# A change to a kernel

A Trainium2 kernel in raw Bass. Each change is traced through the code before it is run; then its result is given, and at the end why.

## The inputs

From the reference program:

~~~python
kernel_name = 'mk_adaln_ffn_d2_seqx_r8_a4c9dd'
~~~

The reference program's inputs, by name, type and shape:

~~~text
x: float32 [128, 32, 512]
itok_B_78_3631: int32 [128]
itok_B_3_7: int32 [128]
L0_cond_log_dt: float32 [32]
L0_cond_C: float32 [32, 64, 2]
L0_cond_log_A_real: float32 [32, 64]
L0_cond_A_imag: float32 [32, 64]
L0_cond_D: float32 [32]
L0_ffn_base_w: float32 [512, 512]
L0_ffn_base_b: float32 [512]
L0_ffn_A: float32 [64, 512]
L0_ffn_B: float32 [16, 512, 64]
L0_ffn_router_w: float32 [16, 512]
L1_cond_weight: float32 [8, 512, 512]
L1_ffn_weight: float32 [512, 512]
L1_ffn_bias: float32 [512]
L1_ffn_centroids: float32 [64, 512]
L1_ffn_assignments: int32 [512]
~~~

## The kernel

This version passes the check below. Parts that the changes do not touch are left out, as marked.

~~~python
import math
from contextlib import ExitStack
import concourse.bass as bass
from concourse import mybir
P = 128
B, H, L = 128, 32, 512
LB = L // P
NM = 64
E, R = 16, 64
NP = E * R // P
AR = R + E
IDS = 8
C = 64
GH = 4
NG = H // GH
# ... lines 16 to 24 stand in the diff
FA, FB = 16, 32
KPITCH = L + P
SCALING = 0.5
# ... lines 28 to 34 stand in the diff
I32 = mybir.dt.int32
U32 = mybir.dt.uint32
ALU = mybir.AluOpType
ACT = mybir.ActivationFunctionType
AX = mybir.AxisListType.X
def build(nc, x, lengths, adapter_ids, log_dt, ssm_c, log_a_real, a_imag, ssm_d, base_w, base_b,
          lora_a, lora_b, router_w, cond_w, ffn_w, ffn_bias, centroids, assignments, out):
    ctx = ExitStack()
    def sem(name):
        return ctx.enter_context(nc.semaphore(name))
    def alloc(stack, name, shape, dt=F32):
        return stack.enter_context(nc.sbuf_tensor(name, shape, dt))
    k_dram = nc.dram_tensor("k_rev", (2, H, KPITCH), F32, kind="Internal").ap()
    x1_dram = nc.dram_tensor("x1_sorted", (B * H, L), F32, kind="Internal").ap()
    with ctx:
        ident = alloc(ctx, "ident", [P, P])
        tile_id = alloc(ctx, "tile_adapter", [1, NTD], I32)
        tile_src = alloc(ctx, "tile_of_part", [1, NTD], I32)
        sort_row = alloc(ctx, "sorted_row", [P, NG], U32)
        sort_now = alloc(ctx, "sorted_row_of_group", [P, 1], U32)
        slot_off = alloc(ctx, "slot_threshold_added", [P, NTD])
        slot_row = alloc(ctx, "slot_out_row", [P, NTD], U32)
        w_id = alloc(ctx, "cond_w", [P, LB, L])
        onehot = alloc(ctx, "centroids_then_assignments", [C, L])[:, :]
        cent_raw = onehot
# ... lines 60 to 153 left out
        slot_v = carve(TB * NTD).rearrange("p (q t) -> p q t", q=TB)
        match = carve(TB * NTD).rearrange("p (q t) -> p q t", q=TB)
        h_less = carve(1)
        pad_add = carve(1)
        row_f = carve(NTD)
        row_pad = carve(NTD)
        l0.close()
        l1 = ExitStack()
        mwc = alloc(l1, "merged_w_and_c", [P, IDS, LB, 2, 2, HALF], F32R)
        fold = ExitStack()
        w_sp = [alloc(fold, f"cond_w_{m}", [P, LB, L], F32R) for m in ("hi", "lo")]
        wf = [alloc(fold, f"ffn_wT_and_centroidsT_{n}", [P, LB, 2, HALF], F32R) for n in ("hi", "lo")]
# ... lines 166 to 191 stand in the diff
        def bank(name):
            return ctx.enter_context(nc.psum_tensor(name, [P, 512], F32))
        accp = [ctx.enter_context(nc.psum_tensor(f"acc{j}", [P, 2, 512], F32)) for j in range(GH // 2)]
        acc = [accp[i // 2][:, i % 2, :] for i in range(GH)]
# ... lines 196 to 202 stand in the diff
        s_db = sem("d_and_base_b_loaded")
        s_w0l = sem("base_w_loaded")
        s_arl = sem("a_router_loaded")
        s_bl = sem("lora_b_loaded")
# ... lines 207 to 211 left out
        s_dn = sem("dve_layer1_chain")
# ... lines 213 to 266 left out
        m_ps = sem("merged_in_psum")
        m_hi = sem("merged_hi")
        m_lo = sem("merged_lo")
        s_l1l = sem("ffn_bias_loaded")
        s_asg = sem("assignments_loaded")
        s_l1c = sem("layer1_consts")
        xd_ps = sem("dots_x1T_in_psum")
# ... lines 274 to 279 stand in the diff
        dt_exp = sem("dots_exp_ready")
        cnt_ps = sem("hit_counts_in_psum")
        cs_rdy = sem("cluster_sel_ready")
        rs_ps = sem("row_sel_in_psum")
        s_rl = [sem(f"rows_loaded_{n}") for n in range(RB)]
        xe_ps = sem("x1T_in_psum")
        xe_hi = sem("x1T_hi")
        xe_lo = sem("x1T_lo")
# ... lines 288 to 296 stand in the diff
                return bw[part][:, k, :]
            if k < NP + LB:
                return w0[part][:, k - NP, :]
            if k < NWT:
                return arw[part][:, :, :]
            if k < NWT + LB:
                return wf[part][:, k - NWT, :, 0:L // 2]
            return wf[part][:, :, :, L // 2:HALF]
        def weight_in_psum(k, cols):
            src = acc[k % GH][:, 0:cols]
            if k == NWT - 1:
                return src.rearrange("p (k c) -> p k c", k=LB)
            if k < NWT:
                return src
# ... lines 311 to 316 stand in the diff
                self.others = {}
            def after(self, ins, other=None):
                if other is not None:
                    self.others[other.name] = self.others.get(other.name, 0) + 1
                    ins.then_inc(other, 1)
                    self.eng.wait_ge(other, self.others[other.name])
                    return
                self.n += 1
                ins.then_inc(self.s, 1)
                self.eng.wait_ge(self.s, self.base + self.n)
        def load_x(sp, n, i, g):
            sp.dma_start(xg[n][:, i, :], x[:, bass.ds(GH * g + i, 1), :].rearrange("b h l -> b (h l)")
                         ).then_inc(s_x[n][i], 16)
        hankel = bass.AP(k_dram.tensor, 0, [[1, P], [H * KPITCH, 2], [KPITCH, H], [1, L]])
        def load_hankel(sp, g, i):
            src = hankel[:, :, bass.ds(GH * g + i, 1), :].rearrange("p s h l -> p s (h l)")
            sp.dma_start(sk[i][:, :, :].bitcast(F32), src).then_inc(s_sk[i], 16)
        @block.sync
        def _(sp):
            def twice(t):
                return bass.AP(t.tensor, 0, [[NM, H], [0, 2], [1, NM]])
# ... lines 338 to 340 left out
            sp.dma_start(dt_bc, bass.AP(log_dt.tensor, 0, [[0, P], [1, H]])).then_inc(s_par, 16)
            sp.dma_start(len_i, bass.AP(lengths.tensor, 0, [[0, P], [1, B]])).then_inc(s_len, 16)
# ... lines 343 to 345 left out
            sp.dma_start(w_id[:, :, :], base_w.rearrange("(a p) l -> p a l", p=P)).then_inc(s_w0l, 16)
# ... lines 347 to 352 left out
            sp.dma_start(b0_bc[:, :], bass.AP(base_b.tensor, 0, [[0, P], [1, L]])).then_inc(s_db, 16)
            sp.dma_start(ids_ri, bass.AP(adapter_ids.tensor, 0, [[0, P], [1, B]])).then_inc(s_ids, 16)
# ... lines 355 to 359 left out
            sp.dma_start(w_id[:, :, :], ffn_w.rearrange("(a p) o -> p a o", p=P)).then_inc(s_fwl, 16)
# ... lines 361 to 371 left out
            def load_block(e, k):
                cols = slice(P * k, P * k + P)
                src = cw[bass.ds(e, 1), :, :, cols].rearrange("e p a k -> p (e a) k")
                sp.dma_start(w_id[:, :, cols], src).then_inc(s_cwl[k], 16)
# ... lines 376 to 378 left out
            sp.dma_start(onehot.bitcast(I32), bass.AP(assignments.tensor, 0, [[0, C], [1, L]])).then_inc(s_asg, 16)
# ... lines 380 to 383 left out
            with sp.Fori(0, (NG - 2) // XB) as t:
# ... lines 385 to 391 left out
            with sp.Fori(0, IDS - 1) as e:
# ... lines 393 to 396 left out
                sp.wait_ge(x1_st[n], 16 * len(range(n, NG, XB)))
            sp.wait_ge(t_rdy, 5)
            x1_tiles = x1_dram.rearrange("(t p) l -> t p l", p=P)
            def load_rows(t, dst, s):
# ... lines 401 to 429 stand in the diff
            return t.rearrange("p (h o) -> p h o", o=1).broadcast_to([P, H, n])
        def row(t, n):
            return t.rearrange("p (o b) -> p o b", o=1).broadcast_to([P, H, n])
# ... lines 433 to 439 stand in the diff
            chain.after(g.affine_select(out=ident[:, :], in_=ident[:, :], compare_op=ALU.not_equal, fill=1.0, base=0,
                            pattern=[[-1, P]], channel_multiplier=1), s_id)
            chain.after(g.memset(d_add, 0.0))
# ... lines 443 to 456 left out
            chain.after(g.iota(slot_v, [[1, TB], [TB, NTD]], base=0, channel_multiplier=0, **imprecise), s_sort)
# ... lines 458 to 472 left out
            for a in range(4):
                g.tensor_copy(w_rev[:, a, :].rearrange("p (k q) -> p k q", q=P),
                              w_id[:, a, :].rearrange("p (k q) -> p k q", q=P)[:, :, ::-1]).then_inc(s_rev, 1)
# ... lines 476 to 489 left out
            def x_bias(h, n, i):
                pool.wait_ge(u_ps, h + 1)
                g.tensor_tensor(xg[n][:, i, :], xg[n][:, i, :], b0_bc[:, :], ALU.add).then_inc(xb_rdy, 1)
# ... lines 493 to 497 left out
            last_row = pool.to_reg(B * H - 1)
# ... lines 499 to 503 left out
            def sorted_rows(gr):
                g.tensor_copy(sort_now[:, :], sort_row[:, bass.ds(gr, 1)]).then_inc(sn_rdy, 1)
            def scatter(gr, n, last):
# ... lines 507 to 510 left out
                g.indirect_dma_start(x1_groups, bass.IndirectOffsetOnAxis(ap=sort_now[:, 0:1], axis=0),
                                     xg[n][:, :, :].rearrange("p i l -> p (i l)"), None, bounds_check=last_group,
                                     oob_is_err=False).then_inc(x1_st[n], 16)
            def group(gr, n, stores):
                first, last = isinstance(gr, int) and gr == 0, isinstance(gr, int) and gr == NG - 1
                nxt = GH * gr + GH
                if not first:
                    scatter(gr - 1, (n - 1) % XB, False)
                if not last:
                    y_low(nxt, 0)
                g_low(gr, 0)
                g_low(gr, 1)
                for i in range(1, GH):
                    if not last:
                        y_low(nxt + i, i)
                    g_low(gr, i + 1)
                    if i == 1 and not first:
                        pool.wait_ge(x1_st[(n - 1) % XB], 16 * stores)
                        sorted_rows(gr)
                for i in range(GH - 1):
                    if not last:
                        x_bias(nxt + i, (n + 1) % XB, i)
                    g_low(gr, i + 5)
                if first:
# ... lines 535 to 537 left out
            with pool.Fori(0, (NG - 2) // XB) as t:
# ... lines 539 to 542 left out
            pool.wait_ge(t_rdy, 5)
            pool.wait_ge(m_ps, LB * IDS)
            g.memset(hitmax[:, :, :], 0.0).then_inc(s_l1c, 1)
# ... lines 546 to 574 stand in the diff
            act.wait_ge(s_par, 64)
            a.activation(S["dt"], dt_bc, ACT.Exp).then_inc(s_dt, 1)
            act.wait_ge(s_parT, 1)
            a.activation(S["ear"], par[:, 0, :], ACT.Exp).then_inc(s_dt, 1)
            act.wait_ge(s_t0, 1)
            a.activation(S["ea"], S["nal"], ACT.Exp, scale=-1.0).then_inc(s_mags, 1)
            a.activation(S["tnh"], S["nal"], ACT.Tanh, scale=-0.5).then_inc(s_mags, 1)
            act.wait_ge(s_mag, 2)
            a.activation(v_mag, v_mag, ACT.Exp, scale=-1.0).then_inc(s_mags, 1)
            a.activation(a_mag, a_mag, ACT.Exp, scale=-float(FB)).then_inc(s_mags, 1)
            act.wait_ge(s_t0, 2)
            a.activation(S["sn"], S["t0"], ACT.Sin, scale=TURN).then_inc(s_sin, 1)
            a.activation(S["sh"], S["t0"], ACT.Sin, scale=TURN / 2).then_inc(s_sin, 1)
            act.wait_ge(s_fr, 1)
            a.activation(a_ph, a_ph, ACT.Sin, scale=TURN).then_inc(s_sin, 1)
            act.wait_ge(s_fr, 2)
            a.activation(v_ph, v_ph, ACT.Sin, scale=TURN).then_inc(s_sin, 1)
            for k in range(NWT):
                act.wait_ge(s_wps, k + 1)
                cols = LB * AR if k == NWT - 1 else L
                a.activation(weight_out(k, 0), weight_in_psum(k, cols), ACT.Copy).then_inc(s_whi, 1)
            def layer1_weight_high(k):
# ... lines 597 to 599 left out
                a.activation(weight_out(NWT + k, 0), weight_in_psum(NWT + k, L if k < LB else LB * C), ACT.Copy
                             ).then_inc(s_whi, 1)
            def split_high(e, k):
# ... lines 603 to 605 left out
                else:
                    act.wait_ge(m_ps, LB * e + k - 3)
                a.activation(w_sp[0][:, :, P * k:P * k + P], w_id[:, :, P * k:P * k + P], ACT.Copy).then_inc(cw_hi, 1)
            def u_high(h, i, first=False):
# ... lines 610 to 612 left out
                a.activation(uT[i % 2][0][:, :, :], wb[0][:, :], ACT.Copy).then_inc(u_hi, 1)
            def y_high(h, i, first=False):
# ... lines 615 to 617 left out
                a.activation(yT[0][:, :, i, :], y32[i % 2][:, :, :], ACT.Copy).then_inc(y_hi, 1)
            def ar_evac(gr):
                act.wait_ge(ar_ps, gr + 1)
                a.activation(lgT[:, :], wb[0][R:AR, :], ACT.Copy).then_inc(ar_ev, 1)
                a.activation(res[0:R, :], wb[0][0:R, :], ACT.Copy).then_inc(ar_ev, 1)
            def g_high(gr, j):
# ... lines 624 to 626 left out
                a.activation(gT[j % 2][0][:, :], g32[j % 2][:, :], ACT.Copy).then_inc(g_hi, 1)
# ... lines 628 to 635 left out
            def group(gr, last):
                nxt = GH * gr + GH
# ... lines 638 to 641 left out
                a.activation(rex[:, :, :], rex[:, :, :], ACT.Exp).then_inc(r_exp, 1)
                if not last:
                    u_high(nxt, 0)
                    y_high(nxt, 0)
                    u_high(nxt + 1, 1)
                act.wait_ge(ct_ps, gr + 1)
                a.activation(cTs[:, :], bb[1][0:2 * E, :], ACT.Copy).then_inc(ct_sb, 1)
                g_high(gr, 0)
                g_high(gr, 1)
                for i in range(1, GH):
                    if not last:
                        y_high(nxt + i, i)
                        if i + 1 < GH:
                            u_high(nxt + i + 1, i + 1)
# ... lines 656 to 660 left out
            with act.Fori(0, NG - 1) as gr:
                group(gr, False)
            group(NG - 1, True)
            def x_high(t, n, ps, hi):
                act.wait_ge(ps, t + 1)
# ... lines 666 to 672 stand in the diff
                             accp[k % 2][:, :, 0:HALF], ACT.Copy).then_inc(m_hi, 1)
            for n in range(XB):
                act.wait_ge(x1_st[n], 16 * len(range(n, NG, XB)))
            with act.Fori(0, IDS - 1) as e:
                for k in range(LB):
                    merged_high(e, k)
# ... lines 679 to 712 stand in the diff
                for half in range(2):
                    v.tensor_copy(modes[:, 2 + q, NM * half:NM * half + NM], c_raw[:, :, q]).then_inc(s_stk, 1)
            dve.wait_ge(s_len, 16)
            chain.after(v.tensor_copy(len_f, len_i))
            dve.wait_ge(s_cst, 6)
            for k in range(LB):
                chain.after(v.tensor_scalar(mask[:, k, :], len_f, pos[:, k:k + 1], None, ALU.is_gt))
            dve.wait_ge(s_parP, 1)
            v.tensor_copy(par, bb[0][:, 0:4 * H].rearrange("p (q h) -> p q h", q=4)).then_inc(s_parT, 1)
            dve.wait_ge(s_parT, 1)
            dve.wait_ge(s_dt, 2)
            def tt(o, x0, x1, op):
                chain.after(v.tensor_tensor(S.get(o, o) if isinstance(o, str) else o,
                                            S[x0] if isinstance(x0, str) else x0,
                                            S[x1] if isinstance(x1, str) else x1, op))
            def ts(o, x0, s0, s1, op0, op1):
                chain.after(v.tensor_scalar(S[o] if isinstance(o, str) else o,
                                            S[x0] if isinstance(x0, str) else x0, s0, s1, op0, op1))
# ... lines 731 to 735 left out
            ts("tr", "tu", MAGIC, MAGIC, ALU.add, ALU.subtract)
# ... lines 737 to 775 left out
            for half, (f1, s1, f2, s2) in enumerate((("cr", 2.0, "ci", -2.0), ("ci", -2.0, "cr", -2.0))):
                rows = slice(NM * half, NM * half + NM)
# ... lines 778 to 785 left out
            v.tensor_tensor(a_ph[:, 0, :, :], a_ph[:, 0, :, :], a_ph[:, 1, :, :], ALU.add).then_inc(s_uv, 1)
# ... lines 787 to 802 left out
            def before(t, of):
# ... lines 804 to 836 left out
            def sort_places():
# ... lines 838 to 845 left out
                v.tensor_scalar(sort_row[:, :], g_iota, place[:, 5:6], None, ALU.add).then_inc(t_rdy, 1)
# ... lines 847 to 854 left out
            def sort_tables():
                dve.wait_ge(t_tab, 1)
                slot1 = wb[1][:, 0:NTD]
                v.tensor_scalar(slot_off[:, :], slot1, 0.5, 1e30, ALU.is_lt, ALU.mult).then_inc(t_rdy, 1)
                chain.after(v.tensor_scalar(row_f, slot1, float(H), h_less, ALU.mult, ALU.add))
                chain.after(v.tensor_scalar(row_pad, slot1, 0.5, pad_add, ALU.is_lt, ALU.mult))
                v.tensor_tensor(slot_row[:, :], row_f, row_pad, ALU.add).then_inc(t_rdy, 1)
                v.tensor_copy(tile_id[:, :], wb[1][0:1, 64:64 + NTD]).then_inc(t_rdy, 1)
                v.tensor_copy(tile_src[:, :], wb[1][0:1, 128:128 + NTD]).then_inc(t_rdy, 1)
# ... lines 864 to 873 left out
            def gated(gr, j):
# ... lines 875 to 877 left out
                v.tensor_tensor(g32[j % 2][:, :], bb[j % 2][:, :], res[:, :], ALU.mult).then_inc(g_mul, 1)
            def routing(gr):
                ch = Chain(dve, s_rt, ROUTE * gr)
# ... lines 881 to 925 left out
            def group(gr, n, last, first=False):
                nxt = GH * gr + GH
# ... lines 928 to 939 left out
                for i in range(1, GH):
                    if not last:
                        y_mask(nxt + i, i)
                        if i + 1 < GH:
                            u_low(nxt + i + 1, i + 1)
                    gated(gr, i + 1)
                    if first:
                        (sort_one_hot, sort_starts, sort_parts)[i - 1]()
                for j in range(GH + 1, NP):
                    gated(gr, j)
                    if first and j > GH + 1:
                        (sort_places, sort_slots)[j - GH - 2]()
                for i in range(GH):
                    dve.wait_ge(a_done, GH * gr + i + 1)
                    dve.wait_ge(xb_rdy, GH * gr + i + 1)
                    v.tensor_tensor(xg[n][:, i, :], acc[i][:, :], xg[n][:, i, :], ALU.add).then_inc(x1_rdy, 1)
                if first:
                    sort_tables()
            group(0, 0, False, True)
            with dve.Fori(0, (NG - 2) // XB) as t:
# ... lines 960 to 962 left out
            def x_low(t, n, hi, lo):
                dve.wait_ge(hi, t + 1)
                v.tensor_tensor(xts[n][1][:, :, :], wb[n][:, :].rearrange("p (k b) -> p k b", k=LB),
# ... lines 966 to 998 stand in the diff
                                accp[k % 2][:, :, 0:HALF],
                                mwc[:, bass.ds(e, 1), k, 0, :, :].rearrange("p e h c -> p (e h) c").bitcast(F32),
                                ALU.subtract).then_inc(m_lo, 1)
            with dve.Fori(0, IDS - 1) as e:
# ... lines 1003 to 1007 left out
            dve.wait_ge(s_l1c, 3)
            dve.wait_ge(t_rdy, 5)
            dve.wait_ge(s_asg, 16)
# ... lines 1011 to 1059 stand in the diff
            pe.wait_ge(s_id, 1)
            pe.wait_ge(s_stk, 4)
            for q in range(4):
                last = nc.tensor.transpose(bb[0][:, H * q:H * q + H], modes[:, q, :], ident[0:H, 0:H])
            last.then_inc(s_parP, 1)
            def weight(k):
                if k >= GH:
                    pe.wait_ge(s_wlo, k - GH + 1)
                bank = acc[k % GH]
# ... lines 1069 to 1071 left out
                elif k < NP + LB:
# ... lines 1073 to 1075 left out
                elif k < NWT:
                    pe.wait_ge(s_rev, 5)
                    src = [(ar_rev[:, P * a:P * a + P], AR * a) for a in range(LB)]
                elif k < NWT + LB:
                    a0 = k - NWT
                    pe.wait_ge(s_fwl, 32)
                    src = [(w_id[:, a, P * a0:P * a0 + P], P * a) for a in range(4)]
                else:
                    src = [(cent_raw[:, P * a:P * a + P], C * a) for a in range(LB)]
                for s, at in src:
                    rows, cols = s.shape[0], s.shape[1]
# ... lines 1087 to 1104 left out
            def y_conv(h, i, loads):
                pe.wait_ge(u_lo, h + 1)
                pe.wait_ge(s_sk[i], 16 * loads)
# ... lines 1108 to 1114 left out
            def ar_project(gr):
                pe.wait_ge(y_lo, GH * gr + GH)
                steps = [(a, b, k) for a, b in ((0, 0), (1, 0), (0, 1)) for k in range(LB)]
# ... lines 1118 to 1136 left out
            def gates(gr, j):
                if j >= 2:
                    pe.wait_ge(g_mul, NP * gr + j - 1)
                mm(bb[j % 2][:, :], sel[:, j, :], cTs[:, :], start=True, stop=True).then_inc(bc_ps, 1)
# ... lines 1141 to 1175 left out
            def group(gr, n, last, loads, first=False):
                nxt, n2 = GH * gr + GH, (n + 1) % XB
# ... lines 1178 to 1193 left out
                for i in range(1, GH):
                    if not last:
                        pe.wait_ge(y_ms, nxt + i)
# ... lines 1197 to 1211 left out
            with pe.Fori(0, (NG - 2) // XB) as t:
# ... lines 1213 to 1215 left out
            def transpose_rows(src, bank):
                for k in range(LB):
                    last = nc.tensor.transpose(wb[bank][:, P * k:P * k + P], src[:, P * k:P * k + P], ident[:, :])
                return last
            def merge(e, k):
                pe.wait_ge(cw_lo, LB * e + k + 1)
                if isinstance(e, int) and e == 0 and k < 2:
                    pe.wait_ge(x1_rdy, GH * NG + 2 * k + 2)
                else:
                    pe.wait_ge(m_lo, LB * e + k - 1)
                steps = [(a, b, o) for a, b in ((0, 0), (0, 1), (1, 0)) for o in range(LB)]
                for s in steps:
                    a, b, o = s
                    for h in range(2):
                        m = mm(accp[k % 2][:, h, 0:HALF], w_sp[a][:, o, P * k:P * k + P], wf[b][:, o, h, :],
                               start=s == steps[0], stop=s == steps[-1])
                m.then_inc(m_ps, 1)
            for k in range(LB):
                merge(0, k)
# ... lines 1235 to 1316 stand in the diff
_OUTS = [((B, H, L), "float32")]
def kernel(**inputs):
    import numpy as _np
    import concourse.bacc as _bacc
# ... lines 1321 to 1324 left out
    for name in _INS:
        a = _np.ascontiguousarray(inputs[name])
        arrays[f"in_{name}_dram"] = a
        args.append(nc.dram_tensor(f"in_{name}_dram", a.shape, _mybir.dt.from_np(a.dtype), kind="ExternalInput").ap())
    for i, (shape, dtype) in enumerate(_OUTS):
        dt = _mybir.dt.from_np(_np.dtype(dtype))
        args.append(nc.dram_tensor(f"out_{i}_dram", shape, dt, kind="ExternalOutput").ap())
# ... lines 1332 to 1335 left out
~~~

## The check

Each version is built for the chip and then run in the instruction-level simulator with its race detector on. The run must end, and the outputs must be finite and agree with the reference within bounds. A version can fail by a data race, a semaphore race, a deadlock, NaN or inf, wrong values, a read of memory that it has not written, or a refusal by the build. The simulator fills memory that was never written with NaN and refuses most reads of bytes that still belong to an earlier tile. The race detector takes semaphore waits and drains, with what follows from them, as order. Queue order serves between TensorE's matmuls and transposes, except in the row-tile case below; on another engine it does not order a compute instruction's write after an earlier compute instruction's read, whatever the distance. It also counts as data races, when nothing orders them, two engines on one PSUM bank and 32-partition quadrant, reads included; two matmuls from different row tiles of one tiling mode into one bank and quadrant; and two Pool instructions in which different Q7 cores both read or both write the same 16 partitions, the cores being counted from each operand's start partition. A wait on an engine's compute instruction covers its earlier compute instructions. Most reads of SBUF or PSUM bytes last written under another tensor's name are refused, padding included.

## Change 1, to the kernel above

~~~diff
--- before.py
+++ after.py
@@ -16,9 +16,19 @@
 XB = 3
 TB = 4
 NT = B // TB + IDS - 1
-TD = 5
-TK = 3
-NTD = TD * IDS
+TD = 8
+TS = 5
+NTD = TD * TS
+TURNS = [(0, 3, 6), (0, 4), (0, 3, 6), (0, 4), (0, 4)]
+KEEP = [len(turns) for turns in TURNS]
+ORDER = [TD * st + (TURNS[st].index(w) if w in TURNS[st] else w + sum(v > w for v in TURNS[st]))
+         for st in range(TS) for w in range(TD)]
+HOLD = [t for t in ORDER if t % TD < KEEP[t // TD]]
+NH = len(HOLD)
+LATER = [t for t in range(NT) if t not in HOLD]
+NL = len(LATER)
+ENDS = [e for i in range(NL) for e in [(True, i)] + ([(False, i // 2)] if i % 2 and i // 2 < NH else [])]
+NB = 15
 RB = 6
 WIDE = 2 * (L // 2 + C // 2)
 HALF = WIDE // 2
@@ -28,7 +38,6 @@
 MAGIC = 1.5 * 2.0 ** 23
 TURN = 6.283185
 ROUTE = 24
-DOTS = 6
 NWT = LB + 1 + NP
 F32 = mybir.dt.float32
 F32R = mybir.dt.float32r
@@ -166,26 +175,21 @@
         xts = [[alloc(fold, f"x1T_{m}_{n}", [P, LB, P], F32R) for m in ("hi", "lo")] for n in range(2)]
         rows2 = [alloc(fold, f"dots_rows_{n}", [P, L]) for n in range(2)]
         dots = alloc(fold, "dots", [P, TD, C])
-        dexp = alloc(fold, "dots_exp", [P, TD, C])
-        hits = alloc(fold, "hits", [P, TD, C])
         hitmax = alloc(fold, "hit_any_of_step", [P, TD, C])
         dmax = alloc(fold, "dots_max", [P, TD])
         dsum = alloc(fold, "dots_sum", [P, TD])
         dthr = alloc(fold, "dots_threshold", [P, TD])
         query = alloc(fold, "query_sel", [P, NTD])
+        hitany = alloc(fold, "hit_any", [P, C])
+        ones = alloc(fold, "ones", [P, P])
+        csel = alloc(fold, "cluster_sel", [C, P])
+        cidx = alloc(fold, "cluster_index", [C, 1])
         fold.close()
-        rows = [t[:, :] for t in rows2] + [w_id[:, n, :] for n in range(LB)]
-        outt = [alloc(l1, f"out_tile_{n}", [P, L])[:, :] for n in range(RB)]
-        dense = [alloc(l1, f"dense_{n}", [P, L]) for n in range(2)]
-        dsel = [alloc(l1, f"dense_sel_{n}", [P, L]) for n in range(RB)]
+        x1_rows = [t[:, :] for t in rows2] + [w_id[:, n, :] for n in range(LB)]
+        kept = [alloc(l1, f"dense_tile_{n}", [P, L])[:, :] for n in range(NB)]
         rowsel = alloc(l1, "row_sel", [P, L])
         b1_bc = alloc(l1, "ffn_bias_bc", [P, L])
-        row_now = [alloc(l1, f"out_row_of_tile_{n}", [P, 1], U32) for n in range(RB)]
-        hitany = alloc(l1, "hit_any", [P, C])
-        ones = alloc(l1, "ones", [P, P])
-        csel = alloc(l1, "cluster_sel", [C, P])
-        cidx = alloc(l1, "cluster_index", [C, 1])
-        assert (2 * RB + 2 + 2) * L + 8 * RB + C + 2 * P + 8 <= 4 * LB * L + 2 * LB * WIDE
+        assert (NB + 2) * L <= 4 * LB * L + 2 * LB * WIDE // 2 * 2
         l1.close()
         k_split = [yT[n][0:FA, :, :, :].rearrange("a k i b -> a (k i b)")[:, 0:H * FB]
                    .rearrange("a (h b) -> a h b", h=H) for n in range(2)]
@@ -196,7 +200,11 @@
         wb = [bank(f"work{i}") for i in range(2)]
         bb = [bank(f"bcast{i}") for i in range(2)]
         db = acc[2:] + acc[:2] + [t[:, :] for t in bb]
-        dotb = [[t[:, :] for t in bb], acc[:2]]
+        free, home = list(range(NH, NB)), {}
+        for later, i in ENDS:
+            home[later, i] = free.pop(0) if later else i
+            free.append(home[later, i])
+        uses = [[e for e in ENDS if home[e] == n] for n in range(NB)]
         s_par = sem("params_loaded")
         s_ids = sem("ids_loaded")
         s_len = sem("lengths_loaded")
@@ -274,6 +282,9 @@
         xd_hi = sem("dots_x1T_hi")
         xd_lo = sem("dots_x1T_lo")
         dm_ps = sem("dots_in_psum")
+        dk_ev = sem("dots_of_kept_tile_copied")
+        kp_ev = sem("kept_tile_evacuated")
+        kp_b = sem("kept_tile_plus_bias")
         dt_half = sem("dots_halves_copied")
         dt_ev = sem("dots_evacuated")
         dt_sh = sem("dots_shifted_ready")
@@ -288,9 +299,10 @@
         ft_ps = sem("dense_in_psum")
         ft_ev = sem("dense_evacuated")
         ft_sel = sem("dense_selected")
+        kp_sel = sem("kept_tile_selected")
         o_rdy = sem("out_tile_ready")
-        row_rdy = sem("out_rows_of_tile_ready")
-        s_out = [sem(f"out_stored_{n}") for n in range(RB)]
+        ok_rdy = sem("out_of_kept_tile_ready")
+        s_out = [sem(f"out_stored_{n}") for n in range(NB)]
         block = ctx.enter_context(nc.Block())
         def weight_out(k, part):
             if k < NP:
@@ -311,6 +323,10 @@
             if k < NWT + LB:
                 return src.rearrange("p (h c) -> p h c", h=2)
             return src.rearrange("p (k h c) -> p k h c", k=LB, h=2)
+        def row_load(g):
+            return 16 * (g // RB + 1)
+        def end_of(later, i):
+            return ENDS.index((later, i))
         class Chain:
             def __init__(self, eng, s, base=0):
                 self.eng, self.s, self.base, self.n = eng, s, base, 0
@@ -401,29 +417,24 @@
                 src = sp.value_load(tile_src[0:1, bass.ds(t, 1)], min_val=0, max_val=B // TB - 1)
                 sp.dma_start(dst, x1_tiles[bass.ds(src, 1), :, :].rearrange("t p l -> (t p) l")
                              ).then_inc(s, 16)
-            for w in range(TD):
-                if w == 2:
+            for g in range(NTD):
+                if g == 2:
                     sp.wait_ge(cw_lo, LB * IDS)
-                load_rows(w, rows[w], s_rl[w])
-            with sp.Fori(1, IDS) as st:
-                for w in range(TD):
-                    sp.wait_ge(xd_ps, TD * st + w - TD + 1)
-                    load_rows(TD * st + w, rows[w], s_rl[w])
-            for n in range(RB):
-                if n < TD:
-                    sp.wait_ge(xd_ps, NTD - TD + n + 1)
-                load_rows(n, rows[n], s_rl[n])
-            sp.wait_ge(m_ps, LB * IDS)
-            sp.dma_start(b1_bc[:, :], bass.AP(ffn_bias.tensor, 0, [[0, P], [1, L]])).then_inc(s_l1l, 16)
-            with sp.Fori(1, NT // RB) as c:
-                for n in range(RB):
-                    sp.wait_ge(o_rdy, RB * c + n + 1)
-                    load_rows(RB * c + n, rows[n], s_rl[n])
-            for t in range(NT // RB * RB, NT):
-                sp.wait_ge(o_rdy, t + 1)
-                load_rows(t, rows[t % RB], s_rl[t % RB])
-            for n in range(RB):
-                sp.wait_ge(s_out[n], 16 * len(range(n, NT, RB)))
+                if g >= RB:
+                    sp.wait_ge(xd_ps, g - RB + 1)
+                load_rows(ORDER[g], x1_rows[g % RB], s_rl[g % RB])
+                if g == 2:
+                    sp.wait_ge(m_ps, LB * IDS)
+                    sp.dma_start(b1_bc[:, :], bass.AP(ffn_bias.tensor, 0, [[0, P], [1, L]])).then_inc(s_l1l, 16)
+            for f, (later, i) in enumerate(ENDS):
+                if f < RB:
+                    sp.wait_ge(xd_ps, NTD + f - RB + 1)
+                else:
+                    was_later, j = ENDS[f - RB]
+                    sp.wait_ge(o_rdy if was_later else ok_rdy, j + 1)
+                load_rows(LATER[i] if later else HOLD[i], x1_rows[(NTD + f) % RB], s_rl[(NTD + f) % RB])
+            for n in range(NB):
+                sp.wait_ge(s_out[n], 16 * len(uses[n]))
         S = {name: small[:, k, :] for k, name in enumerate(
             "dt ear th nal tu tr t0 ea tnh sn sh em1 t1 t2 t3 er1 ei den rden gr gi cr ci k1 k2 u32 r32 t32".split())}
         def bc(t, n):
@@ -433,7 +444,6 @@
         @block.gpsimd
         def _(pool):
             g = nc.gpsimd
-            pool.sem_inc(o_rdy, RB)
             chain = Chain(pool, s_pool)
             imprecise = dict(allow_small_or_imprecise_dtypes=True)
             chain.after(g.memset(ident[:, :], 0.0))
@@ -546,29 +556,23 @@
             g.memset(ones[:, :], 1.0).then_inc(s_l1c, 1)
             g.iota(cidx[:, :], [[0, 1]], base=0, channel_multiplier=1, **imprecise).then_inc(s_l1c, 1)
             out_rows = out.rearrange("b h l -> (b h) l")
-            def next_row(t, n, stores):
-                if not (isinstance(stores, int) and stores == 0):
-                    pool.wait_ge(s_out[n], 16 * stores)
-                g.tensor_copy(row_now[n][:, :], slot_row[:, bass.ds(t, 1)]).then_inc(row_rdy, 1)
-            def finish(t, n, loads):
-                pool.wait_ge(ft_sel, t + 1)
-                pool.wait_ge(s_rl[n], 16 * (loads + (IDS if n < TD else 0)))
-                pool.wait_ge(row_rdy, t + 1)
-                g.tensor_tensor(outt[n], dsel[n][:, :], rows[n], ALU.add).then_inc(o_rdy, 1)
-                pool.wait_ge(o_rdy, t + RB + 1)
-                next_row(t + 1, (n + 1) % RB, loads - 1 + (n + 1) // RB)
-                g.indirect_dma_start(out_rows, bass.IndirectOffsetOnAxis(ap=row_now[n][:, 0:1], axis=0),
-                                     outt[n], None, bounds_check=last_row, oob_is_err=False
+            pool.wait_ge(s_l1l, 16)
+            for j in range(NH):
+                pool.wait_ge(kp_ev, j + 1)
+                g.tensor_tensor(kept[j], kept[j], b1_bc[:, :], ALU.add).then_inc(kp_b, 1)
+            def store(later, i):
+                t, n = LATER[i] if later else HOLD[i], home[later, i]
+                pool.wait_ge(o_rdy if later else ok_rdy, i + 1)
+                g.indirect_dma_start(out_rows, bass.IndirectOffsetOnAxis(ap=slot_row[:, t:t + 1], axis=0),
+                                     kept[n], None, bounds_check=last_row, oob_is_err=False
                                      ).then_inc(s_out[n], 16)
-            pool.wait_ge(m_ps, LB * IDS)
-            next_row(0, 0, 0)
-            for t in range(RB):
-                finish(t, t, 1)
-            with pool.Fori(1, NT // RB) as c:
-                for n in range(RB):
-                    finish(RB * c + n, n, c + 1)
-            for t in range(NT // RB * RB, NT):
-                finish(t, t % RB, t // RB + 1)
+            for f, (later, i) in enumerate(ENDS):
+                if later:
+                    pool.wait_ge(ft_sel, i + 1)
+                    pool.wait_ge(s_rl[(NTD + f) % RB], row_load(NTD + f))
+                    g.tensor_tensor(kept[home[later, i]], kept[home[later, i]], x1_rows[(NTD + f) % RB], ALU.add
+                                    ).then_inc(o_rdy, 1)
+                store(later, i)
         @block.scalar
         def _(act):
             a = nc.scalar
@@ -666,7 +670,12 @@
                 a.activation(xts[n][0][:, :, :], wb[n][:, :], ACT.Copy).then_inc(hi, 1)
             def dots_exp(st):
                 act.wait_ge(dt_sh, st + 1)
-                a.activation(dexp[:, :, :], dots[:, :, :], ACT.Exp, scale=10.0).then_inc(dt_exp, 1)
+                a.activation(dots[:, :, :], dots[:, :, :], ACT.Exp, scale=10.0).then_inc(dt_exp, 1)
+            def keep(t):
+                j = HOLD.index(t)
+                act.wait_ge(dm_ps, ORDER.index(t) + 1)
+                a.activation(kept[j].rearrange("p (h c) -> p h c", h=2), accp[j % 2][:, :, 0:L // 2], ACT.Copy
+                             ).then_inc(kp_ev, 1)
             def merged_high(e, k):
                 act.wait_ge(m_ps, LB * e + k + 1)
                 a.activation(mwc[:, bass.ds(e, 1), k, 0, :, :].rearrange("p e h c -> p (e h) c"),
@@ -679,34 +688,23 @@
                     split_high(e + 1, k)
             for k in range(LB):
                 merged_high(IDS - 1, k)
-            def dots_step(st, n, first):
-                for w in range(TD):
-                    x_high(TD * st + w, (n + w) % 2, xd_ps, xd_hi)
-                    if w == 2 and not first:
-                        dots_exp(st - 1)
-            dots_step(0, 0, True)
-            with act.Fori(0, IDS // 2 - 1) as t:
-                for n in range(2):
-                    dots_step(2 * t + n + 1, 1 - n, False)
-            dots_step(IDS - 1, 1, False)
+            for g in range(NTD):
+                x_high(g, g % 2, xd_ps, xd_hi)
+                if g and ORDER[g - 1] in HOLD:
+                    keep(ORDER[g - 1])
+                if g % TD == 2 and g > TD:
+                    dots_exp(g // TD - 1)
             x_high(0, 0, xe_ps, xe_hi)
             x_high(1, 1, xe_ps, xe_hi)
-            dots_exp(IDS - 1)
-            for n in range(1, RB):
-                x_high(n + 1, (n + 1) % 2, xe_ps, xe_hi)
-            with act.Fori(1, NT // RB) as c:
-                for n in range(RB):
-                    x_high(RB * c + n + 1, (n + 1) % 2, xe_ps, xe_hi)
-            for t in range(NT // RB * RB + 1, NT):
-                x_high(t, t % 2, xe_ps, xe_hi)
+            dots_exp(TS - 1)
+            for i in range(2, NL):
+                x_high(i, i % 2, xe_ps, xe_hi)
         @block.vector
         def _(dve):
             v = nc.vector
             dve.sem_inc(x1_rdy, GH)
-            dve.sem_inc(dt_ev, 4)
             dve.sem_inc(xd_lo, 2)
             dve.sem_inc(xe_lo, 2)
-            dve.sem_inc(ft_ev, RB)
             chain = Chain(dve, s_dve)
             dve.wait_ge(s_par, 64)
             for q in range(2):
@@ -966,33 +964,41 @@
                                 xts[n][0][:, :, :].bitcast(F32), ALU.subtract).then_inc(lo, 1)
             def per_tile(t):
                 return t.rearrange("p (t o) -> p t o", o=1).broadcast_to([P, TD, C])
-            def dots_part(st, n, part):
-                ch = Chain(dve, s_dn, DOTS * st + (0, 0, 1, 3, 5)[part])
+            def dots_of_kept(t):
+                j = HOLD.index(t)
+                dve.wait_ge(dm_ps, ORDER.index(t) + 1)
+                v.tensor_copy(dots[:, t % TD, :].rearrange("p (h c) -> p h c", h=2), accp[j % 2][:, :, L // 2:HALF]
+                              ).then_inc(dk_ev, 1)
+            ch = Chain(dve, s_dn)
+            def dots_part(st, part):
                 if part == 0:
                     dve.wait_ge(dm_ps, TD * st + TD)
-                    halves = [(slice(0, TK), dotb[n][0][:, 0:2 * C * TK].rearrange("p (t m c) -> p t m c", t=TK, m=2)),
-                              (slice(TK, TD), dotb[n][1][:, 0:2 * C * (TD - TK)]
-                               .rearrange("p (t m c) -> p t m c", t=TD - TK, m=2))]
-                    for ts_, h in halves:
-                        v.tensor_copy(dots[:, ts_, :], h[:, :, 1, :]).then_inc(dt_half, 1)
+                    first = KEEP[st]
+                    banks = [(slice(first, first + 4), bb[0][:, :]), (slice(first + 4, TD), bb[1][:, 0:2 * C * (TD - first - 4)])]
+                    for at, bank in banks:
+                        v.tensor_copy(dots[:, at, :], bank.rearrange("p (t m c) -> p t m c", m=2, c=C)[:, :, 1, :]
+                                      ).then_inc(dt_half, 1)
                     dve.wait_ge(dt_half, 2 * st + 2)
-                    for ts_, h in halves:
-                        v.tensor_tensor(dots[:, ts_, :], dots[:, ts_, :], h[:, :, 0, :], ALU.add).then_inc(dt_ev, 1)
+                    for at, bank in banks:
+                        v.tensor_tensor(dots[:, at, :], dots[:, at, :],
+                                        bank.rearrange("p (t m c) -> p t m c", m=2, c=C)[:, :, 0, :], ALU.add
+                                        ).then_inc(dt_ev, 1)
                 elif part == 1:
-                    dve.wait_ge(dt_ev, 2 * st + 6)
+                    dve.wait_ge(dt_ev, 2 * st + 2)
+                    dve.wait_ge(dk_ev, sum(KEEP[:st + 1]))
                     ch.after(v.reduce_max(dmax[:, :], dots[:, :, :], AX))
                     v.tensor_tensor(dots[:, :, :], dots[:, :, :], per_tile(dmax[:, :]), ALU.subtract
                                     ).then_inc(dt_sh, 1)
                 elif part == 2:
                     dve.wait_ge(dt_exp, st + 1)
-                    ch.after(v.reduce_sum(dsum[:, :], dexp[:, :, :], AX))
-                    ch.after(v.scalar_tensor_tensor(dthr[:, :], dsum[:, :], 0.01, slot_off[:, bass.ds(TD * st, TD)],
+                    ch.after(v.reduce_sum(dsum[:, :], dots[:, :, :], AX))
+                    ch.after(v.scalar_tensor_tensor(dthr[:, :], dsum[:, :], 0.01, slot_off[:, TD * st:TD * st + TD],
                                                     ALU.mult, ALU.add))
                 elif part == 3:
-                    ch.after(v.tensor_tensor(hits[:, :, :], dexp[:, :, :], per_tile(dthr[:, :]), ALU.is_gt))
-                    ch.after(v.reduce_max(query[:, bass.ds(TD * st, TD)], hits[:, :, :], AX))
+                    ch.after(v.tensor_tensor(dots[:, :, :], dots[:, :, :], per_tile(dthr[:, :]), ALU.is_gt))
+                    ch.after(v.reduce_max(query[:, TD * st:TD * st + TD], dots[:, :, :], AX))
                 else:
-                    ch.after(v.tensor_tensor(hitmax[:, :, :], hitmax[:, :, :], hits[:, :, :], ALU.max))
+                    ch.after(v.tensor_tensor(hitmax[:, :, :], hitmax[:, :, :], dots[:, :, :], ALU.max))
             def merged_low(e, k):
                 dve.wait_ge(m_hi, LB * e + k + 1)
                 v.tensor_tensor(mwc[:, bass.ds(e, 1), k, 1, :, :].rearrange("p e h c -> p (e h) c"),
@@ -1011,49 +1017,51 @@
             v.tensor_copy(onehot, onehot.bitcast(I32)).then_inc(cs_rdy, 1)
             dve.wait_ge(cs_rdy, 1)
             v.tensor_scalar(onehot, onehot, cidx[:, 0:1], None, ALU.is_equal).then_inc(cs_rdy, 1)
-            def dots_step(st, n, first):
-                for w in range(TD):
-                    x_low(TD * st + w, (n + w) % 2, xd_hi, xd_lo)
-                    if not first:
-                        dots_part(st - 1, 1 - n, w)
-            dots_step(0, 0, True)
-            with dve.Fori(0, IDS // 2 - 1) as t:
-                for n in range(2):
-                    dots_step(2 * t + n + 1, 1 - n, False)
-            dots_step(IDS - 1, 1, False)
+            for g in range(NTD):
+                x_low(g, g % 2, xd_hi, xd_lo)
+                if g >= TD and g % TD == 0:
+                    dots_part(g // TD - 1, 0)
+                if g and ORDER[g - 1] in HOLD:
+                    dots_of_kept(ORDER[g - 1])
+                if g >= TD and 0 < g % TD < 5:
+                    dots_part(g // TD - 1, g % TD)
             x_low(0, 0, xe_hi, xe_lo)
-            dots_part(IDS - 1, 1, 0)
+            dots_part(TS - 1, 0)
             x_low(1, 1, xe_hi, xe_lo)
-            for part in range(1, TD):
-                dots_part(IDS - 1, 1, part)
-            ch = Chain(dve, s_dn, DOTS * IDS)
-            ch.after(v.reduce_max(hitany[:, :], hitmax[:, :, :].rearrange("p t c -> p c t"), AX))
+            for part in range(1, 5):
+                dots_part(TS - 1, part)
+            v.reduce_max(hitany[:, :], hitmax[:, :, :].rearrange("p t c -> p c t"), AX).then_inc(cs_rdy, 1)
             x_low(2, 0, xe_hi, xe_lo)
             dve.wait_ge(cnt_ps, 1)
             v.tensor_scalar(csel[:, :], bb[0][0:C, 0:P], 0.5, None, ALU.is_gt).then_inc(cs_rdy, 1)
             dve.wait_ge(rs_ps, 1)
             v.tensor_copy(rowsel[:, :], bb[1][:, :]).then_inc(cs_rdy, 1)
-            dve.wait_ge(cs_rdy, 4)
+            dve.wait_ge(cs_rdy, 5)
             dve.wait_ge(s_l1l, 16)
-            def select(t, n):
-                dve.wait_ge(ft_ps, t + 1)
-                v.tensor_tensor(dense[n % 2][:, :], db[n][:, :], b1_bc[:, :], ALU.add).then_inc(ft_ev, 1)
-                dve.wait_ge(ft_ev, t + RB + 1)
-                dve.wait_ge(o_rdy, t + 1)
-                v.scalar_tensor_tensor(dsel[n][:, :], dense[n % 2][:, :], query[:, bass.ds(t, 1)],
-                                       rowsel[:, :], ALU.mult, ALU.mult).then_inc(ft_sel, 1)
-            for n in range(RB):
-                if n > 1:
-                    x_low(n + 1, (n + 1) % 2, xe_hi, xe_lo)
-                select(n, n)
-            with dve.Fori(1, NT // RB) as c:
-                for n in range(RB):
-                    x_low(RB * c + n + 1, (n + 1) % 2, xe_hi, xe_lo)
-                    select(RB * c + n, n)
-            for t in range(NT // RB * RB, NT):
-                if t + 1 < NT:
-                    x_low(t + 1, (t + 1) % 2, xe_hi, xe_lo)
-                select(t, t % RB)
+            def select(i):
+                n = home[True, i]
+                dve.wait_ge(ft_ps, i + 1)
+                before = uses[n].index((True, i))
+                if before:
+                    dve.wait_ge(s_out[n], 16 * before)
+                v.tensor_tensor(kept[n], db[i % RB], b1_bc[:, :], ALU.add).then_inc(ft_ev, 1)
+                dve.wait_ge(ft_ev, i + 1)
+                v.scalar_tensor_tensor(kept[n], kept[n], query[:, LATER[i]:LATER[i] + 1], rowsel[:, :],
+                                       ALU.mult, ALU.mult).then_inc(ft_sel, 1)
+            def select_kept(j, f):
+                dve.wait_ge(kp_b, j + 1)
+                v.scalar_tensor_tensor(kept[j], kept[j], query[:, HOLD[j]:HOLD[j] + 1], rowsel[:, :],
+                                       ALU.mult, ALU.mult).then_inc(kp_sel, 1)
+                dve.wait_ge(kp_sel, j + 1)
+                dve.wait_ge(s_rl[(NTD + f) % RB], row_load(NTD + f))
+                v.tensor_tensor(kept[j], kept[j], x1_rows[(NTD + f) % RB], ALU.add).then_inc(ok_rdy, 1)
+            for f, (later, i) in enumerate(ENDS):
+                if later:
+                    if 2 < i + 1 < NL:
+                        x_low(i + 1, (i + 1) % 2, xe_hi, xe_lo)
+                    select(i)
+                else:
+                    select_kept(i, f)
         @block.tensor
         def _(pe):
             mm = nc.tensor.matmul
@@ -1235,82 +1243,89 @@
             with pe.Fori(1, IDS) as e:
                 for k in range(LB):
                     merge(e, k)
-            def transpose_tile(st, w, n):
-                pe.wait_ge(xd_lo, TD * st + w + 1)
-                pe.wait_ge(s_rl[w], 16 * (st + 1))
-                transpose_rows(rows[w], (n + w) % 2).then_inc(xd_ps, 1)
-            def dots_tile(st, w, n):
-                t = TD * st + w
-                pe.wait_ge(xd_lo, t + 3)
-                if w == 0:
-                    pe.wait_ge(dt_ev, 2 * st + 2)
-                ad = pe.value_load(tile_id[0:1, bass.ds(t, 1)], min_val=0, max_val=IDS - 1)
-                bank, at = (dotb[n][0], 2 * C * w) if w < TK else (dotb[n][1], 2 * C * (w - TK))
+            def transpose_tile(g):
+                pe.wait_ge(xd_lo, g + 1)
+                pe.wait_ge(s_rl[g % RB], row_load(g))
+                transpose_rows(x1_rows[g % RB], g % 2).then_inc(xd_ps, 1)
+            def adapter(t):
+                return pe.value_load(tile_id[0:1, t:t + 1], min_val=0, max_val=IDS - 1)
+            def dots_tile(g, t):
+                st, at = t // TD, t % TD - KEEP[t // TD]
+                pe.wait_ge(xd_lo, g + 3)
+                if st and at == 0:
+                    pe.wait_ge(dt_ev, 2 * st)
+                ad = adapter(t)
+                to = bb[at // 4][:, 2 * C * (at % 4):2 * C * (at % 4) + 2 * C]
                 for a in range(2):
-                    halves = slice(0, 2 - a)
-                    to = bank[:, at:at + C * (2 - a)].rearrange("p (m h c) -> p m h c", m=2 - a, h=2)
+                    out4 = to[:, 0:C * (2 - a)].rearrange("p (m h c) -> p m h c", m=2 - a, h=2)
                     for k in range(LB):
-                        m = mm(to, xts[(n + w) % 2][a][:, k, :],
-                               mwc[:, bass.ds(ad, 1), k, halves, :, L // 2:HALF].rearrange("p e m h c -> p (e m) h c"),
+                        m = mm(out4, xts[g % 2][a][:, k, :],
+                               mwc[:, bass.ds(ad, 1), k, 0:2 - a, :, L // 2:HALF].rearrange("p e m h c -> p (e m) h c"),
                                start=(a == k == 0), stop=(a == 1 and k == LB - 1))
                 m.then_inc(dm_ps, 1)
-            def dots_step(st, n, last=False):
-                for w in range(TD):
-                    if w + 1 < TD:
-                        transpose_tile(st, w + 1, n)
-                    elif last:
-                        transpose_first()
-                    else:
-                        transpose_tile(st + 1, 0, 1 - n)
-                    dots_tile(st, w, n)
-            def transpose_first():
-                pe.wait_ge(xd_lo, NTD + 1)
-                pe.wait_ge(s_rl[0], 16 * (IDS + 1))
-                transpose_rows(rows[0], 0).then_inc(xe_ps, 1)
-            pe.wait_ge(m_lo, LB * IDS)
-            transpose_tile(0, 0, 0)
-            with pe.Fori(0, IDS // 2 - 1) as t:
-                for n in range(2):
-                    dots_step(2 * t + n, n)
-            dots_step(IDS - 2, 0)
-            dots_step(IDS - 1, 1, True)
-            def row_select():
-                pe.wait_ge(s_l1c, 3)
-                pe.wait_ge(s_dn, DOTS * IDS + 1)
-                mm(bb[0][0:C, 0:P], hitany[:, :], ones[:, :], start=True, stop=True).then_inc(cnt_ps, 1)
-                pe.wait_ge(cs_rdy, 3)
-                mm(bb[1][:, :], csel[:, :], onehot, start=True, stop=True).then_inc(rs_ps, 1)
-            def dense_tile(t, n, loads):
-                if not (isinstance(t, int) and t + 1 == NT):
-                    nxt = n + 1
-                    pe.wait_ge(xe_lo, t + 2)
-                    if isinstance(t, int) and t == 0:
-                        pe.wait_ge(xd_lo, NTD + 2)
-                    pe.wait_ge(s_rl[nxt % RB], 16 * (loads + nxt // RB + (IDS if nxt % RB < TD else 0)))
-                    transpose_rows(rows[nxt % RB], nxt % 2).then_inc(xe_ps, 1)
-                pe.wait_ge(xe_lo, t + 3)
-                pe.wait_ge(ft_ev, t + 1)
-                if isinstance(t, int) and t in (2, 3):
-                    pe.wait_ge(dt_ev, 2 * IDS + t + 1)
-                if isinstance(t, int) and t in (4, 5):
-                    pe.wait_ge(cs_rdy, t - 1)
-                e = pe.value_load(tile_id[0:1, bass.ds(t, 1)], min_val=0, max_val=IDS - 1)
+            def kept_tile(g, t):
+                j = HOLD.index(t)
+                pe.wait_ge(xd_lo, g + 3)
+                if j >= 2:
+                    pe.wait_ge(kp_ev, j - 1)
+                    pe.wait_ge(dk_ev, j - 1)
+                ad = adapter(t)
                 steps = [(a, b, k) for a, b in ((0, 0), (0, 1), (1, 0)) for k in range(LB)]
                 for s in steps:
                     a, b, k = s
-                    m = mm(db[n].rearrange("p (h c) -> p h c", h=2), xts[n % 2][a][:, k, :],
+                    for h in range(2):
+                        m = mm(accp[j % 2][:, h, 0:HALF], xts[g % 2][a][:, k, :],
+                               mwc[:, bass.ds(ad, 1), k, b, h, :].rearrange("p e c -> p (e c)"),
+                               start=s == steps[0], stop=s == steps[-1])
+                m.then_inc(dm_ps, 1)
+            def transpose_later(i):
+                if i < 2:
+                    pe.wait_ge(xd_lo, NTD + i + 1)
+                else:
+                    pe.wait_ge(xe_lo, i + 1)
+                g = NTD + end_of(True, i)
+                pe.wait_ge(s_rl[g % RB], row_load(g))
+                transpose_rows(x1_rows[g % RB], i % 2).then_inc(xe_ps, 1)
+            pe.wait_ge(m_lo, LB * IDS)
+            transpose_tile(0)
+            for g in range(NTD):
+                if g + 1 < NTD:
+                    transpose_tile(g + 1)
+                else:
+                    transpose_later(0)
+                if ORDER[g] in HOLD:
+                    kept_tile(g, ORDER[g])
+                else:
+                    dots_tile(g, ORDER[g])
+            def row_select():
+                pe.wait_ge(s_l1c, 3)
+                pe.wait_ge(cs_rdy, 3)
+                mm(bb[0][0:C, 0:P], hitany[:, :], ones[:, :], start=True, stop=True).then_inc(cnt_ps, 1)
+                pe.wait_ge(cs_rdy, 4)
+                mm(bb[1][:, :], csel[:, :], onehot, start=True, stop=True).then_inc(rs_ps, 1)
+            def dense_tile(i):
+                pe.wait_ge(xe_lo, i + 3)
+                if i >= RB:
+                    pe.wait_ge(ft_ev, i - RB + 1)
+                elif i < 4:
+                    pe.wait_ge(kp_ev, NH)
+                    pe.wait_ge(dk_ev, NH)
+                else:
+                    pe.wait_ge(cs_rdy, i)
+                e = adapter(LATER[i])
+                steps = [(a, b, k) for a, b in ((0, 0), (0, 1), (1, 0)) for k in range(LB)]
+                for s in steps:
+                    a, b, k = s
+                    m = mm(db[i % RB].rearrange("p (h c) -> p h c", h=2), xts[i % 2][a][:, k, :],
                            mwc[:, bass.ds(e, 1), k, b, :, 0:L // 2].rearrange("p e h c -> p (e h) c"),
                            start=s == steps[0], stop=s == steps[-1])
                 m.then_inc(ft_ps, 1)
-            for n in range(RB):
-                dense_tile(n, n, 1)
-                if n == 1:
+            for i in range(NL):
+                if i + 1 < NL:
+                    transpose_later(i + 1)
+                dense_tile(i)
+                if i == 1:
                     row_select()
-            with pe.Fori(1, NT // RB) as c:
-                for n in range(RB):
-                    dense_tile(RB * c + n, n, c + 1)
-            for t in range(NT // RB * RB, NT):
-                dense_tile(t, t % RB, t // RB + 1)
 _INS = ["x", "itok_B_78_3631", "itok_B_3_7", "L0_cond_log_dt", "L0_cond_C", "L0_cond_log_A_real", "L0_cond_A_imag",
         "L0_cond_D", "L0_ffn_base_w", "L0_ffn_base_b", "L0_ffn_A", "L0_ffn_B", "L0_ffn_router_w",
         "L1_cond_weight", "L1_ffn_weight", "L1_ffn_bias", "L1_ffn_centroids", "L1_ffn_assignments"]
~~~

### Trace

**1. The hunks, in order.**
- Constants: TD 5→8, TS=5, NTD still 40; new TURNS, KEEP, ORDER, HOLD, LATER, ENDS, NB=15. DOTS and TK go.
- Buffers: `dexp` and `hits` go; `hitany`, `ones`, `csel`, `cidx` move into `fold`; `kept` (15 tiles) replaces `outt`, `dense`, `dsel`; `row_now` goes.
- PSUM and homes: `dotb` goes; `home` and `uses` assign `kept` slots.
- Semaphores: `dk_ev`, `kp_ev`, `kp_b`, `kp_sel`, `ok_rdy` added; `row_rdy` removed; `s_out` grows to NB.
- SP: unrolled row loads; bias load after the third tile.
- Pool: bias added to kept tiles, adds and stores in ENDS order; `sem_inc(o_rdy, RB)` goes.
- ACT: in-place Exp on `dots`; new `keep`.
- DVE: `dots_of_kept`, recast `dots_part`, `select`, `select_kept`; the incs of `dt_ev` and `ft_ev` go.
- PE: `kept_tile`, `dots_tile`, `transpose_later`, `dense_tile` with new waits.

**2. Constants by hand.** NT = 32+7 = 39. KEEP = [3,2,3,2,2], so NH = 12. ORDER for step 0 is 0,3,4,1,5,6,2,7; for step 1 it is 8,10,11,12,9,13,14,15; step 2 is 16,19,20,17,21,22,18,23. HOLD = [0,1,2,8,9,16,17,18,24,25,32,33]. LATER leaves out tile 39, so NL = 27, and ENDS has 39 entries. These agree with each other.

**3. Space.** Does `kept` run over live `fold` data? `w_sp` takes 2·4·512 = 4096 floats and `wf` 2·4·576 = 4608, together 8704. `kept` plus `rowsel` plus `b1_bc` is 17·512 = 8704. They end exactly where `xts` begins, so `xts`, `rows2`, `dots` and the moved small tensors stay clear. The assert passes (8704 <= 12800). `fold` itself grows by a few hundred bytes; the total cannot be formed from the printed lines.

**4. First write to `kept` against old `w_sp`/`wf` reads.** `keep` waits `dm_ps`, incremented by PE after `pe.wait_ge(m_lo, LB * IDS)` and after all merges. The bias load waits `m_ps` 32. The merges are the last readers, so the reuse is ordered, and each `kept[j]` is written over all 512 columns before anything reads it.

**5. Slot reuse.** `free` starts [12,13,14]; later 0 takes 12, later 1 takes 13, slot 0 is appended after the kept end, later 2 takes 14, later 3 takes 12, later 4 takes 13, later 5 takes 0. `select` waits `s_out[n]` for 16 times the earlier uses, and each slot has its own semaphore with one store in flight. That closes the reuse.

**6. PE pace.** `transpose_tile(g+1)` waits `xd_lo >= g+2`; with the initial 2 that is x_low(g-1), the last user of that `wb` bank's parity. `kept_tile` waits `g+3`, which is x_low(g). With j=2 it needs `kp_ev` 1 and `dk_ev` 1, both supplied two turns before. No cycle shows. `row_select` needs `cs_rdy` 3, given by the two onehot operations and `hitany`; 4 and 5 come from `csel` and `rowsel`. `dense_tile` 4 and 5 wait 4 and 5, matching banks bb[0] and bb[1].

**7. Dots banks.** With KEEP 3, five other tiles use 4·128 = 512 columns of bb[0] and 128 of bb[1]; with KEEP 2, 512 and 256. `dots_part` 0 reads the same extents, after `dm_ps >= TD*st+TD`. Next step's first dots tile waits `dt_ev >= 2*st`. Legal and ordered.

**8. Kept tile's PSUM evacuation.** For g=0, t=0, j=0, PE writes `accp[0][:, h, 0:HALF]`, h = 0 and 1. Each h is 512 fp32, a whole 2 KiB bank, so acc[0] and acc[1] each hold 256 dense columns and 32 dots columns. Two readers follow:
- ACT: `act.wait_ge(dm_ps, ORDER.index(t) + 1)`, then reads `accp[j % 2][:, :, 0:L // 2]`.
- DVE: `dve.wait_ge(dm_ps, ORDER.index(t) + 1)`, then reads `accp[j % 2][:, :, L // 2:HALF]`.

Is anything putting one before the other? At trip g=1 ACT issues `x_high(1)`, then `keep(0)`. DVE issues `x_low(1)`, which waits `xd_hi >= 2`, the increment of x_high(1). That stands before `keep(0)` on ACT and says nothing of `keep(0)` itself. ACT waits nothing from DVE here: the next such wait is `dt_sh` at g=10. `kp_ev` is waited by PE and Pool only; `dk_ev` by PE, and by DVE itself in part 1. So both engines may read banks acc[0] and acc[1], all four quadrants, at the same time once `dm_ps` reaches 1. The Trainium skill's PSUM page says that a ScalarE read against a VectorE read in one bank and quadrant collides even on disjoint columns. The check counts it as a race. The old `merged_high`/`merged_low` pair had `m_hi` between them; this pair has nothing.

**9. Does it repeat?** For j=1 (t=1, g=3, read at trip 4) and j=11 (t=33, g=36, read at trip 37) the same two waits stand on `dm_ps` alone. `kept_tile` j waiting `kp_ev`/`dk_ev` protects only PE's rewrite. All twelve kept tiles share the fault.

**10. `dots` between steps.** There is one `dots` buffer. At g=8 DVE runs `dots_part(0, 0)`. At g=9 ORDER[8] = 8 is held, so `dots_of_kept(8)` writes `dots[:, 0, :]`, and only then does `dots_part(0, 1)` run. Is tile 0's column still needed? Part 1 takes `reduce_max` over all eight columns, and tile 0's dots are already gone. Tile 8's values go through step 0's softmax and are replaced by hits before step 1 wants them. Queries and hit counts would be computed from the wrong columns. Furthermore, part 1 waits `dk_ev >= 3`, already met by tiles 0, 1, 2, while the write of tile 8 makes the fourth increment. The `reduce_max` therefore reads bytes that DVE just wrote with no wait on that write; the Trainium skill's VectorE page says its drain does not make this safe.

**11. Remaining places.** `select` waits `ft_ev >= i+1` between its two writes; `select_kept` waits `kp_sel`; `store` waits its add's semaphore. `x1_rows` is refilled after `xd_ps`, `o_rdy` or `ok_rdy` of its last reader. These hold.

**12. Weighing.** Step 8 is met first, at the first kept tile, and needs no particular values: ACT and DVE read the same PSUM banks with no order between them. Step 10 comes a step later, with another unguarded access and wrong columns. No build refusal or deadlock was found ahead of them. The forecast is a data race, a PSUM bank conflict between `keep` and `dots_of_kept`; wrong values would stand behind it.

Verdict before the run: it fails with a data race (chance of passing: 3 in 100).

### Result

The version failed with a data race.

~~~text
PsumBankConflict: PSUM bank conflict (core 0): Activation READ(acc0) and the earlier DVE READ(acc0) both use PSUM bank 0, partitions 0-31, and nothing orders them: the earlier instruction is DVE instruction #563 and engine Activation is only synchronized with DVE instructions through #561.
Prior Instruction I-3808 : DVE TensorCopy wait:S[dots_in_psum]>=1 out=[dt.float32@dots_set:[[512, 128], [1, 64]]] in=[dt.float32@acc0_set+256:[[1024, 128], [512, 2], [1, 32]]]  update:S[dots_of_kept_tile_copied]++1
Current Instruction I-2447 : ACT Activation wait:S[dots_in_psum]>=1 out=[dt.float32@dense_tile_0_set:[[512, 128], [1, 512]]] in=[dt.float32@acc0_set:[[1024, 128], [512, 2], [1, 256]], 0, 1, 0] func=ActivationFunctionType.Copy  update:S[kept_tile_evacuated]++1
~~~

## Trying a fix

Steps 8 and 9 found it: ACT's `keep` (I-2447) and DVE's `dots_of_kept` (I-3808, DVE #563) read acc0 after only `dm_ps` 1; ACT knows DVE through #561. DVE must wait `kp_ev`. Step 10's early overwrite of `dots` is cured by deferring those copies past part 4.

~~~diff
--- before.py
+++ after.py
@@ -968,4 +968,5 @@
                 j = HOLD.index(t)
                 dve.wait_ge(dm_ps, ORDER.index(t) + 1)
+                dve.wait_ge(kp_ev, j + 1)
                 v.tensor_copy(dots[:, t % TD, :].rearrange("p (h c) -> p h c", h=2), accp[j % 2][:, :, L // 2:HALF]
                               ).then_inc(dk_ev, 1)
@@ -1020,10 +1021,13 @@
             for g in range(NTD):
                 x_low(g, g % 2, xd_hi, xd_lo)
-                if g >= TD and g % TD == 0:
-                    dots_part(g // TD - 1, 0)
-                if g and ORDER[g - 1] in HOLD:
-                    dots_of_kept(ORDER[g - 1])
-                if g >= TD and 0 < g % TD < 5:
+                if g >= TD and g % TD < 5:
                     dots_part(g // TD - 1, g % TD)
+                if g < TD or g % TD > 4:
+                    due = ORDER[g - 1:g] if g else []
+                else:
+                    due = ORDER[g - 4:g] if g % TD == 4 else []
+                for t in due:
+                    if t in HOLD:
+                        dots_of_kept(t)
             x_low(0, 0, xe_hi, xe_lo)
             dots_part(TS - 1, 0)
~~~

ACT now reads each kept tile's banks first, and DVE follows on `kp_ev`. Every copy into `dots` falls after the previous step's part 4. The new risk is a deadlock, but tile 18 at g=22 needs `dk_ev` 6, which trip 20 supplies, and ACT's `keep` never waits for DVE's copy of the same tile. No space is added. A hidden fault in left-out lines or the late tiles remains possible. Chance of passing: 80 in 100.

The patched version passed the check.

The run confirms that the patched version is accepted; it was not run on a chip. The `kp_ev` wait cures the bank fault and gives up the overlap of the two reads. The `dm_ps` wait beside it is now redundant. Deferral moves tiles 8, 16, 24 and 32 from trips 9, 17, 25 and 33 to 12, 20, 28 and 36, and puts tile 17's copy at trip 20 behind part 4. No run tested either hunk alone.

## Why change 1 failed

The check's rule decides it: two engines on one PSUM bank and 32-partition quadrant need an order, reads included. Before the change, DVE alone read the dots banks, and `m_hi` separated the readers of the merged banks.

The second fault has its own rule: a buffer shared by successive steps may take the next step's data only after the last read of the old. Before the change, a step's dots entered `dots` only in part 0 (part 1 then shifted them in place), and the exponentials and hits had their own buffers, `dexp` and `hits`. The change put all three in `dots` and added a copy that came too early. Step 10 names tile 8. Tiles 16, 24 and 32 repeat it at trips 17, 25 and 33. At trip 20 tile 17's copy came before part 4 had read step 1's hits.

On a chip the first fault does harm whenever the reads overlap: the Trainium skill's PSUM page measures a ScalarE read with a VectorE read, disjoint columns included, raising `PSUM_COLLISION` with mostly wrong data for the readers. The failing version on a chip: not run.

The trace in hindsight. The forecast of a data race was right, and step 8 decided it. Step 9's trips recount correctly: t=1 at g=3, t=33 at g=36. The result settles step 8's question for tile 0; the other eleven tiles were not reported.

Step 10's second fault agrees with the code, but the failing run stopped before it could show. The patched version mends it together with the first, so no run shows it alone. Step 10 could have gone on to the later steps, where tile 17 overwrites a column of hits.

To carry over. When a change splits the evacuation of one PSUM bank between ScalarE and VectorE, look for an order between the two readers wherever they share a 32-partition quadrant, by a direct wait or through other waits. A shared wait on the matmul orders neither, and disjoint columns do not help.
